# Reordering the start of the second image's token path: the second image's embedding copy moves from VectorE to ScalarE, the low-half split and normalise become their own stages, and one bias load is issued later

A Trainium2 kernel in raw Bass, reviewed for correctness before it was run.

## The reference

~~~python
import numpy as np
import jax
import jax.numpy as jnp
def _softmax(x, axis=-1):
    return jax.nn.softmax(x, axis=axis)
def _gelu(x):
    return jax.nn.gelu(x, approximate=True)
def _silu(x):
    return jax.nn.silu(x)
def _sigmoid(x):
    return jax.nn.sigmoid(x)
def _layernorm(x, axis=-1, eps=1e-05):
    m = jnp.mean(x, axis=axis, keepdims=True)
    v = jnp.var(x, axis=axis, keepdims=True)
    return (x - m) / jnp.sqrt(v + eps)
def _scatter_add(tgt, idx, src, axis=0):
    return tgt.at[idx].add(src)
def _segment_sum(src, seg, n):
    return jax.ops.segment_sum(src, seg, n)
kernel_name = 'mk_vit_tower_d1_tok_img768_r4_dde462'
def setup_inputs(seed: int=0):
    np.random.seed(seed)
    _w = jnp.asarray
    def _rec_inputs():
        import jax
        import jax.numpy as jnp
        _rk = jax.random.key(seed)
        x = -0.00040386 + 0.999972 * jax.random.normal(jax.random.fold_in(_rk, 1), (2, 3, 64, 64), jnp.float32)
        return x
    x = _rec_inputs()
    def _L0_tok_setup():
        import jax, jax.numpy as jnp
        import numpy as np
        PATCH = 4
        SHIFT = PATCH // 2
        EMBED = 192
        PATCH_DIM = 3 * 3 * PATCH * PATCH
        key = jax.random.key(seed)
        k1, k2 = jax.random.split(key)
        x = jax.random.normal(k1, (64, 3, 64, 64), dtype=jnp.float32)
        ln_gamma = jnp.ones((PATCH_DIM,), dtype=jnp.float32)
        ln_beta = jnp.zeros((PATCH_DIM,), dtype=jnp.float32)
        W = jax.random.normal(k2, (PATCH_DIM, EMBED), dtype=jnp.float32) * 0.02
        b = jnp.zeros((EMBED,), dtype=jnp.float32)
        return {'x': x, 'ln_gamma': ln_gamma, 'ln_beta': ln_beta, 'W': W, 'b': b}
    _L0_tok_all = _L0_tok_setup()
    _L0_tok_in = {k: v for k, v in _L0_tok_all.items() if k in ('ln_gamma', 'ln_beta', 'W', 'b')}
    del _L0_tok_all
    def _L0_attn_setup():
        import jax, jax.numpy as jnp
        import numpy as np
        B, S, D, H = (8, 256, 192, 12)
        HS = D // H
        key = jax.random.key(seed)
        k1, k2, k3 = jax.random.split(key, 3)
        x = jax.random.normal(k1, (B, S, D), dtype=jnp.float32)
        W_attn = jax.random.normal(k2, (D, 3 * H * HS), dtype=jnp.float32) * 0.02
        b_attn = jnp.zeros((3 * H * HS,), dtype=jnp.float32)
        W_proj = jax.random.normal(k3, (H * HS, D), dtype=jnp.float32) * 0.02
        b_proj = jnp.zeros((D,), dtype=jnp.float32)
        return {'x': x, 'W_attn': W_attn, 'b_attn': b_attn, 'W_proj': W_proj, 'b_proj': b_proj}
    _L0_attn_all = _L0_attn_setup()
    _L0_attn_in = {k: v for k, v in _L0_attn_all.items() if k in ('W_attn', 'b_attn', 'W_proj', 'b_proj')}
    del _L0_attn_all
    def _L0_ffn_setup():
        import jax, jax.numpy as jnp
        import numpy as np
        DIM = 192
        HIDDEN = 192
        NUM_EXPERTS = 4
        B, S = (16, 512)
        key = jax.random.key(seed)
        ks = jax.random.split(key, 7)
        sd = 1.0 / np.sqrt(DIM)
        sh = 1.0 / np.sqrt(HIDDEN)
        return {'x': jax.random.normal(ks[0], (B, S, DIM), dtype=jnp.float32), 'router_w': jax.random.uniform(ks[1], (DIM, NUM_EXPERTS), jnp.float32, -sd, sd), 'router_b': jax.random.uniform(ks[2], (NUM_EXPERTS,), jnp.float32, -sd, sd), 'w1': jax.random.uniform(ks[3], (NUM_EXPERTS, DIM, HIDDEN), jnp.float32, -sd, sd), 'b1': jax.random.uniform(ks[4], (NUM_EXPERTS, HIDDEN), jnp.float32, -sd, sd), 'w2': jax.random.uniform(ks[5], (NUM_EXPERTS, HIDDEN, DIM), jnp.float32, -sd, sd), 'b2': jax.random.uniform(ks[6], (NUM_EXPERTS, DIM), jnp.float32, -sd, sd)}
    _L0_ffn_all = _L0_ffn_setup()
    _L0_ffn_in = {k: v for k, v in _L0_ffn_all.items() if k in ('router_w', 'router_b', 'w1', 'b1', 'w2', 'b2')}
    del _L0_ffn_all
    return {'x': x, 'L0_tok_ln_gamma': _L0_tok_in['ln_gamma'], 'L0_tok_ln_beta': _L0_tok_in['ln_beta'], 'L0_tok_W': _L0_tok_in['W'], 'L0_tok_b': _L0_tok_in['b'], 'L0_attn_W_attn': _L0_attn_in['W_attn'], 'L0_attn_b_attn': _L0_attn_in['b_attn'], 'L0_attn_W_proj': _L0_attn_in['W_proj'], 'L0_attn_b_proj': _L0_attn_in['b_proj'], 'L0_ffn_router_w': _L0_ffn_in['router_w'], 'L0_ffn_router_b': _L0_ffn_in['router_b'], 'L0_ffn_w1': _L0_ffn_in['w1'], 'L0_ffn_b1': _L0_ffn_in['b1'], 'L0_ffn_w2': _L0_ffn_in['w2'], 'L0_ffn_b2': _L0_ffn_in['b2']}
def reference(x, L0_tok_ln_gamma, L0_tok_ln_beta, L0_tok_W, L0_tok_b, L0_attn_W_attn, L0_attn_b_attn, L0_attn_W_proj, L0_attn_b_proj, L0_ffn_router_w, L0_ffn_router_b, L0_ffn_w1, L0_ffn_b1, L0_ffn_w2, L0_ffn_b2):
    import jax
    import jax.numpy as jnp
    def _L0_tok_ref(x, ln_gamma, ln_beta, W, b):
        import jax, jax.numpy as jnp
        import numpy as np
        PATCH = 4
        SHIFT = PATCH // 2
        EMBED = 192
        PATCH_DIM = 3 * 3 * PATCH * PATCH
        s = SHIFT
        p = PATCH
        xp = jnp.pad(x, ((0, 0), (0, 0), (s, s), (s, s)))
        x_up = xp[..., :-2 * s, s:-s]
        x_left = xp[..., s:-s, :-2 * s]
        out = jnp.concatenate([x, x_up, x_left], axis=1)
        B, C, H, Wd = out.shape
        h, w = (H // p, Wd // p)
        out = out.reshape(B, C, h, p, w, p).transpose(0, 2, 4, 3, 5, 1).reshape(B, h * w, p * p * C)
        mu = jnp.mean(out, axis=-1, keepdims=True)
        var = jnp.var(out, axis=-1, keepdims=True)
        out = (out - mu) * jax.lax.rsqrt(var + 1e-05) * ln_gamma + ln_beta
        return out @ W + b
    def _L0_attn_ref(x, W_attn, b_attn, W_proj, b_proj):
        import jax, jax.numpy as jnp
        import numpy as np
        B, S, D, H = (8, 256, 192, 12)
        HS = D // H
        b, s, d = x.shape
        qkv = (x @ W_attn + b_attn).reshape(b, s, 3, H, HS)
        q, k, v = (qkv[:, :, 0], qkv[:, :, 1], qkv[:, :, 2])
        scale = jnp.sqrt(jnp.asarray(HS, dtype=x.dtype))
        scores = jnp.einsum('bqhd,bkhd->bhqk', q, k) / scale
        causal = jnp.tril(jnp.ones((s, s), dtype=bool))
        scores = jnp.where(causal, scores, -jnp.inf)
        attn = jax.nn.softmax(scores, axis=-1)
        out = jnp.einsum('bhqk,bkhd->bqhd', attn, v).reshape(b, s, H * HS)
        return out @ W_proj + b_proj
    def _L0_ffn_ref(x, router_w, router_b, w1, b1, w2, b2):
        import jax, jax.numpy as jnp
        import numpy as np
        DIM = 192
        HIDDEN = 192
        NUM_EXPERTS = 4
        B, S = (16, 512)
        logits = jnp.einsum('bsd,de->bse', x, router_w) + router_b
        probs = jax.nn.softmax(logits, axis=-1)
        idx = jnp.argmax(probs, axis=-1)
        dispatch = jax.nn.one_hot(idx, NUM_EXPERTS, dtype=x.dtype)
        h = jnp.einsum('bsd,edh->besh', x, w1) + b1[None, :, None, :]
        h = jax.nn.gelu(h, approximate=False)
        y = jnp.einsum('besh,ehd->besd', h, w2) + b2[None, :, None, :]
        out = jnp.einsum('besd,bse->bsd', y, dispatch)
        out = out + x
        return out
    h = _L0_tok_ref(x, L0_tok_ln_gamma, L0_tok_ln_beta, L0_tok_W, L0_tok_b)
    h = h + _L0_attn_ref(_layernorm(h, axis=-1), L0_attn_W_attn, L0_attn_b_attn, L0_attn_W_proj, L0_attn_b_proj)
    h = h + _L0_ffn_ref(_layernorm(h, axis=-1), L0_ffn_router_w, L0_ffn_router_b, L0_ffn_w1, L0_ffn_b1, L0_ffn_w2, L0_ffn_b2)
    return h
_drawn_inputs = setup_inputs
def setup_inputs(seed=0):
    import zlib
    import numpy as np
    out = dict(_drawn_inputs(seed))
    spreads = {'L0_tok_ln_gamma': (1.0, 0.2),
     'L0_tok_ln_beta': (0.0, 0.1),
     'L0_tok_b': (0.0, 0.1),
     'L0_attn_b_attn': (0.0, 0.1),
     'L0_attn_b_proj': (0.0, 0.1)}
    factors = {'L0_ffn_b1': 4.78}
    for name, (base, spread) in spreads.items():
        noise = np.random.default_rng([zlib.crc32(name.encode()), seed]).standard_normal(out[name].shape)
        drawn = base * np.exp(spread * noise) if base else spread * noise
        out[name] = jnp.asarray(drawn.astype(out[name].dtype))
    for name, factor in factors.items():
        out[name] = (out[name] * factor).astype(out[name].dtype)
    return out
~~~

## The kernel before

This version passed the check below.

Parts that the change does not touch are left out, as marked.

~~~python
import concourse.bass as bass
from concourse import mybir
from contextlib import ExitStack
def vit_tower(nc, x, tok_gamma, tok_beta, tok_w, tok_b, w_attn, b_attn, w_proj, b_proj,
              router_w, router_b, w1, b1, w2, b2, out):
    fp32 = mybir.dt.float32
    fp32r = mybir.dt.float32r
    bf16 = mybir.dt.bfloat16
    ALU = mybir.AluOpType
    ACT = mybir.ActivationFunctionType
    AX = mybir.AxisListType
    P = 128
    B, C, IMG, _ = x.shape
    PATCH = 4
    SHIFT = PATCH // 2
    G = IMG // PATCH
    ROWS = C * PATCH
    KINDS = 3
    FK = ROWS * PATCH
    F = KINDS * FK
    FB = F - P
    D = tok_w.shape[1]
    DB = D - P
    S = G * G
    TPB = S // P
    NT = B * TPB
    TOK = B * S
    H = 12
    HS = D // H
    HG = 4
    NG = H // HG
    UNITS = B * NG
    PAIRS = H // 2
    SLOT = 4 * HS
    NE, HID = router_w.shape[1], w1.shape[2]
    NH = NE * HID
    HC = NH // P
    TOK_EPS = 1e-5
    EPS = 1e-5
    SCALE = float(HS) ** -0.5
    MASKED = -1e30
    START = (36,)
    FILL = {"tok_t": (0, 2, 0, 0), "tok": (0, 13, 0, 0), "x2_t": (0, 2)}
    STEADY = {("max_t", 0): (("pv", 0), 4),
              ("qkv", 3): (("pv", 0), 4), ("scores", 2): (("pv", 0), 4)}
    OFF = float(2 ** 30)
    ctx = ExitStack()
    with ctx:
        def sb(name, shape, dt=fp32):
            return ctx.enter_context(nc.sbuf_tensor(name, shape, dt))
        def sem(name):
            return ctx.enter_context(nc.semaphore(name))
# ... lines 53 to 75 left out
        projw = sb("projw", [P, NG, TPB, D])
        projb = sb("projb", [P, D])
        w2_sb = sb("w2_sb", [P, HC, D])
        b2_sb = sb("b2_sb", [NE, D])
# ... lines 80 to 95 left out
        mv = sb("mv", [P, NT, 2])
        var_eps = sb("var_eps", [P, NT])
        rstd = sb("rstd", [P, NT])
        xn = sb("xn", [P, NT, D])
        xs = sb("xs", [P, NT, 2, D], fp32r)
        xt = sb("xt", [P, 3, TOK], fp32r)
        ft_a = sb("ft_a", [P, TOK])
        ft_b = sb("ft_b", [FB + 1, TOK])
        h = sb("h", [P, NT, D])
        halves = sb("halves", [P, 2, 2 * H, 4, HS], fp32r)
        qk_t = sb("qk_t", [P, NG, 4, TOK], fp32r)
        v_aug = sb("v_aug", [P, NT, 2 * H + 1, HS])
        neg_max = sb("neg_max", [P, 2, TPB, HG])
        max_parts = sb("max_parts", [P, 2, TPB, 2, HG], bf16)
        max_t = sb("max_t", [2 * HG, 2, S], bf16)
        probs = sb("probs", [P, 2, HG * (S + P)])
        recip = sb("recip", [P, 2, P])
        ctx_t = sb("ctx_t", [P, B, NG, P])
        best = sb("best", [P, NT])
        tie = sb("tie", [P, NT, NE])
        onehot = sb("onehot", [P, NT, NE])
        onehot_t = sb("onehot_t", [NE, TOK], fp32r)
        others_t = sb("others_t", [NE + 2, TOK], fp32r)
        hidden = sb("hidden", [P, B, HC, S])
        skip = sb("skip", [P, NT, D])
        result = sb("result", [P, NT, D])
        big = [ctx.enter_context(nc.psum_tensor(f"big{i}", [P, 3 * 512], fp32)) for i in range(2)]
        small = [ctx.enter_context(nc.psum_tensor(f"small{i}", [P, 512], fp32)) for i in range(2)]
        ORDER = []
        ORDER += [(stage, int(n)) for stage, n in (use.split() for use in (
            "tok_t 0, tok_t 1, tok 0, tok 1, split 0, x2_t 0, x2_t 1, tok_t 2, tok_t 3, qkv 0, qkv 1, tok 2, tok 3,"
            "v 0, v 1, turn 0, split 1, turn 1,"
            "scores 0, x2_t 2, x2_t 3, qkv 2, v 2, max_t 0, weights 0, scores 1, expo 0, qkv 3, v 3, max_t 1, turn 2, scores 2, turn 3, pv 0, max_t 2, expo 1,"
            "scores 3, expo 2, pv 1, max_t 3, scores 4, expo 3, pv 2, max_t 4, scores 5, expo 4,"
            "proj 0, pv 3, max_t 5, expo 5, norm 0, split 2, pv 4, x3_t 0, pv 5, route 0, hidden 0, proj 1, more 0,"
            "onehot_t 0, more 1, mask 0, norm 1, split 3, y 0, x3_t 1, y 1, route 1, hidden 1, onehot_t 1,"
            "more 2, more 3, mask 1, y 2, y 3").split(","))]
        BIG = [use for use in ORDER if use[0] in ("qkv", "turn", "scores", "expo", "x3_t", "hidden")]
        def small_bank(use):
            if use[0] in ("tok_t", "tok", "x2_t", "y"):
                return use[1] % 2
            return int(use[0] == "pv" and use[1] < UNITS - 1 or use in (("route", 0), ("onehot_t", 0)))
        SMALL = [[use for use in ORDER if use not in BIG and use[0] not in ("v", "split", "weights", "norm", "more", "mask") and small_bank(use) == w]
                 for w in range(2)]
        def big_use(what):
            n = BIG.index(what)
            return n % 2, n // 2
        def small_use(what):
            w = 0 if what in SMALL[0] else 1
            return w, SMALL[w].index(what)
        img_in, up_in, zero_in = sem("img_in"), sem("up_in"), sem("zero_in")
        first_in = sem("first_in")
        pad_done = sem("pad_done")
        patches_done = sem("patches_done")
        tokens_in = [sem(f"tokens_in{t}") for t in range(NT)]
        tokw_in, qkvw_in, projw_in, rw_in = sem("tokw_in"), sem("qkvw_in"), sem("projw_in"), sem("rw_in")
        projb_in, h_biased = sem("projb_in"), sem("h_biased")
        w1_in, w2_in = sem("w1_in"), sem("w2_in")
        gb_in = sem("gb_in")
        consts = sem("consts")
        idents = sem("idents")
        ones_set = sem("ones_set")
        ftb_full, ftb_done = sem("ftb_full"), sem("ftb_done")
        stats_done, aggr_done = sem("stats_done"), sem("aggr_done")
        dve_step = sem("dve_step")
        pool_step = sem("pool_step")
        var_done = sem("var_done")
        rstd_done = sem("rstd_done")
        xn_done = sem("xn_done")
        ft_done, x2t_done, x3t_done = sem("ft_done"), sem("x2t_done"), sem("x3t_done")
        hi_done, lo_done = sem("hi_done"), sem("lo_done")
        turn_full = sem("turn_full")
        turned = [sem(f"turned{g}") for g in range(NG)]
# ... lines 169 to 189 left out
        small_full = [sem(f"small_full{i}") for i in range(2)]
        h_in, h_out, logit_in, max_done = sem("h_in"), sem("h_out"), sem("logit_in"), sem("max_done")
        warm_set, recip_done, proj_zero = sem("warm_set"), sem("recip_done"), sem("proj_zero")
        block = ctx.enter_context(nc.Block())
        def cols(t):
            return slice(P * t, P * t + P)
        def regroup(queue, t):
            i0 = B * (G // TPB) * (t % TPB) + t // TPB
            queue.dma_start(tokens[:, t, :],
                            patches[i0:i0 + B * (G // TPB) - 1:B, :, :]).then_inc(tokens_in[t], 16)
        def load_chunks(queue, dst, rows, done, blocks=1):
            for c, p0, r0, r1 in ((0, 0, 0, P), (1, 0, P, D), (1, DB, 0, DB), (2, 0, DB, D)):
                d = dst[p0:p0 + r1 - r0, c, :]
                if blocks > 1:
                    d = d.rearrange("d (e n) -> d e n", e=blocks)
                queue.dma_start(d, rows(slice(r0, r1))).then_inc(done, 16)
        @block.sync
        def _(sp):
            x_rows = x.rearrange("b c (i r) w -> b i c (r w)", r=PATCH)
            for b in range(B):
                sp.dma_start(img[b:B * G:B, :, :].rearrange("i (c r) w -> i c (r w)", c=C),
                             x_rows[b]).then_inc(img_in, 16)
            sp.dma_start(first_up[:, :, SHIFT:PATCH, :], x[:, :, 0:SHIFT, :]).then_inc(first_in, 16)
            planes = tok_w.rearrange("(q c) n -> c q n", c=F // 16)
            sp.dma_start(tokw_a[:], planes[0:P // 16]).then_inc(tokw_in, 16)
            sp.dma_start(tokw_b[0:FB, :], planes[P // 16:]).then_inc(tokw_in, 16)
            sp.wait_ge(patches_done, 4)
            for t in (0, 2):
                regroup(sp, t)
            sp.dma_start(tokw_b[FB:FB + 1, :], tok_b.rearrange("(a n) -> a n", a=1)).then_inc(tokw_in, 16)
            load_chunks(sp, qkvw, lambda r: w_attn[r], qkvw_in)
            sp.dma_start(projb[:], b_proj.rearrange("(a n) -> a n", a=1).to_broadcast([P, D])).then_inc(projb_in, 16)
            sp.wait_ge(bias_split, 1)
            for i in range(2):
                sp.dma_start(qkv_bias[i:i + 1, :].bitcast(fp32), bias_parts[:, i, 0:NB1].bitcast(fp32)).then_inc(bias_rows, 16)
                sp.dma_start(r_bias[i:i + 1, :].bitcast(fp32), bias_parts[0:NE, i, NB1 + NB2:].bitcast(fp32)).then_inc(bias_rows, 16)
            sp.wait_ge(proj_zero, 1)
            heads = w_proj.rearrange("(g j d) n -> j d g n", g=NG, j=HG)
            for j in range(HG):
                for i in range(TPB):
                    p0 = HS * (TPB * j + i)
                    sp.dma_start(projw[p0:p0 + HS, :, i, :], heads[j]).then_inc(projw_in, 16)
            load_chunks(sp, rw, lambda r: router_w[r], rw_in)
            w1_v = w1.rearrange("e d n -> d e n")
            load_chunks(sp, w1_sb, lambda r: w1_v[r], w1_in, NE)
            sp.dma_start(w2_sb[:], w2.rearrange("e n d -> (e n) d").rearrange("(c p) d -> p c d", p=P))\
                .then_inc(w2_in, 16)
            sp.dma_start(b2_sb[:], b2).then_inc(w2_in, 16)
            sp.wait_ge(hid_set, 1)
            for i in range(2):
                sp.dma_start(hid_rows[NE + i:NE + i + 1, :].bitcast(fp32),
                             bias_parts[:, i, NB1:NB1 + NB2].bitcast(fp32)).then_inc(hid_b1, 16)
            for t in range(NT):
                sp.wait_ge(result_done, t + 1)
                sp.dma_start(out[t // TPB, cols(t % TPB), :], result[:, t, :]).then_inc(out_done, 16)
            sp.wait_ge(out_done, 16 * NT)
        @block.gpsimd
        def _(pool):
            step = [0]
            def link(ins):
                step[0] += 1
                ins.then_inc(pool_step, 1)
                pool.wait_ge(pool_step, step[0])
            link(nc.gpsimd.memset(ident[:], 0.0))
            link(nc.gpsimd.affine_select(out=ident[:], in_=ident[:], compare_op=ALU.not_equal, fill=1.0,
                                         base=0, pattern=[[-1, P]], channel_multiplier=1))
            nc.gpsimd.tensor_copy(ident_b[:], ident[:]).then_inc(idents, 1)
# ... lines 257 to 263 left out
            pool.wait_ge(bias_zero, 1)
            with nc.allow_non_contiguous_dma(reason="small vectors"):
                pool.dma_start(bias_in[:, 0:NB1], b_attn.rearrange("(p c) -> p c", c=NB1)).then_inc(bias_loaded, 16)
                pool.dma_start(bias_in[:, NB1:NB1 + NB2],
# ... lines 268 to 293 left out
            def skips(b):
                pool.wait_ge(xn_done, 2 * NT + TPB * b + TPB)
                s = slice(TPB * b, TPB * b + TPB)
                nc.gpsimd.tensor_tensor(skip[:, s, :], h[:, s, :], xn[:, s, 0:D], ALU.add)\
                    .then_inc(skip_done, 1)
            def low_halves(lo, w, hi, c):
                return nc.gpsimd.tensor_tensor(lo[:, c, :], w[:, c, :], hi[:, c, :].bitcast(fp32), ALU.subtract)
            rstds(0)
            rstds(1)
            for stage, n in ORDER:
                if stage == "expo":
                    causal(n)
                if stage == "tok" and n % TPB == TPB - 1:
                    rstds(n // TPB)
                    if n < TPB:
                        pool.wait_ge(qkvw_hi_done, 1)
                        low_halves(qkvw_lo, qkvw, qkvw_hi, 0).then_inc(qkvw_lo_done, 1)
                if stage == "qkv" and n == 0:
                    link(nc.gpsimd.memset(expert_rows[:], 0.0))
                    ev = expert_rows[:].rearrange("e (f n) -> e f n", f=NE)
                    nc.gpsimd.affine_select(out=ev, in_=ev, compare_op=ALU.not_equal, fill=OFF, base=0,
                                            pattern=[[-1, NE], [0, HID]], channel_multiplier=1).then_inc(consts, 1)
                    for e in range(NE):
                        link(nc.gpsimd.memset(first_wins[:, :, e:e + 1], float(NE - e)))
                if stage == "weights":
                    pool.wait_ge(projb_in, 16)
                    for b in range(B):
                        pool.wait_ge(xn_done, NT + TPB * b + TPB)
                        s = slice(TPB * b, TPB * b + TPB)
                        nc.gpsimd.tensor_tensor(h[:, s, :], h[:, s, :], projb[:].unsqueeze(1).to_broadcast([P, TPB, D]),
                                                ALU.add).then_inc(h_biased, 1)
                    pool.wait_ge(weights_hi, 5)
# ... lines 326 to 334 left out
        def _(act):
            def affine_in(n, vec):
                planes = vec.rearrange("(q c a) -> c q a", c=F // 16, a=1)
                with nc.allow_non_contiguous_dma(reason="a small vector"):
                    act.dma_start(gb_a[:, n:n + 1], planes[0:P // 16]).then_inc(gb_in, 16)
                    act.dma_start(gb_b[0:FB, n:n + 1], planes[P // 16:]).then_inc(gb_in, 16)
# ... lines 341 to 349 left out
            nc.scalar.activation(first_act[:], warm[:, 0:1], ACT.Identity)
            def small_in(what):
                w, n = small_use(what)
                act.wait_ge(small_full[w], n + 1)
                return w
            def tok_turned(t):
                w = small_in(("tok_t", t))
                nc.scalar.activation(ft_a[:, cols(t)], small[w][:, 0:P], ACT.Identity, bias=gb_a[:, 1:2],
                                     scale=gb_a[:, 0:1]).then_inc(ft_done, 1)
            def turned_copy(t):
                w = small_in(("x2_t", t))
                nc.scalar.activation(xt[:, :, cols(t)], small[w][:, 0:3 * P].rearrange("p (c q) -> p c q", c=3),
                                     ACT.Copy).then_inc(x2t_done, 1)
            def x_high(n):
                for t in range(TPB * (n % B), TPB * (n % B) + TPB):
                    act.wait_ge(xn_done, NT * (1 + n // B) + t + 1)
                    nc.scalar.activation(xs[:, t, 0, :], xn[:, t, :], ACT.Copy).then_inc(xhi_done, 1)
            def split_high(t):
                a, n = big_use(("qkv", t))
                act.wait_ge(qk_full, t + 1)
                if t >= 2:
                    a2, n2 = big_use(("turn", t - 2))
                    act.wait_ge(big_full[a2], n2 + 1)
                q = big[a][:, 0:D].rearrange("p (n d) -> p n d", n=H)
                k = big[a][:, D:2 * D].rearrange("p (n d) -> p n d", n=H)
                nc.scalar.activation(halves[:, t % 2, 0:H, 0:2, :], q.unsqueeze(2).to_broadcast([P, H, 2, HS]),
                                     ACT.Copy).then_inc(hi_done, 1)
                nc.scalar.activation(halves[:, t % 2, H:2 * H, 0:4:2, :],
                                     k.unsqueeze(2).to_broadcast([P, H, 2, HS]), ACT.Copy).then_inc(hi_done, 1)
            def values_in(t):
                a, n = big_use(("qkv", t))
                act.wait_ge(big_full[a], n + 1)
                v = big[a][:, 512:512 + D].rearrange("p (n d) -> p n d", n=H)
                nc.scalar.activation(v_aug[:, t, 1:2 * H:2, :], v, ACT.Copy).then_inc(v_done, 1)
            def turned_halves(t):
                a, m = big_use(("turn", t))
                for g in (0, 2):
                    if g == 0:
# ... lines 388 to 390 left out
                    nc.scalar.activation(qk_t[:, g, :, cols(t)],
                                         big[a][:, 512 * g:512 * g + 512].rearrange("p (n q) -> p n q", n=4),
                                         ACT.Copy).then_inc(turned[g], 1)
            def max_rows(u):
                w = small_in(("max_t", u))
                if u >= 2:
                    a, n = big_use(("expo", u - 2))
                    act.wait_ge(big_full[a], n + 1)
                src = small[w][0:2 * HG, 0:P].bitcast(bf16)
                nc.scalar.activation(max_t[:, u % 2, :], src, ACT.Copy).then_inc(maxt_done, 1)
            def exps(u):
                a, n = big_use(("expo", u))
                act.wait_ge(big_full[a], n + 1)
                if u >= 2:
                    w, m = small_use(("pv", u - 2))
                    act.wait_ge(small_full[w], m + 1)
                nc.scalar.activation(probs[:, u % 2, :], big[a][:, :], ACT.Exp, scale=SCALE).then_inc(exp_done, 1)
            def gelu(b):
                a, _ = big_use(("hidden", b))
                for c in range(0, HC, 2):
                    act.wait_ge(hidden_full, (HC * b + c) // 2 + 1)
                    nc.scalar.activation(hidden[:, b, c:c + 2, :],
                                         big[a][:, S * c:S * (c + 2)].rearrange("p (c q) -> p c q", c=2),
                                         ACT.Gelu).then_inc(hidden_done, 1)
            def qkvw_high(c):
                nc.scalar.activation(qkvw_hi[:, c, :], qkvw[:, c, :], ACT.Copy).then_inc(qkvw_hi_done, 1)
            act.wait_ge(gb_in, 16 * 4)
            act.wait_ge(ones_set, 2)
            for stage, n in ORDER:
                if stage == "tok_t":
                    tok_turned(n)
                if (stage, n) == ("tok_t", 1):
                    act.wait_ge(qkvw_in, 16 * 4)
                    qkvw_high(0)
                    qkvw_high(1)
                if stage == "weights":
                    act.wait_ge(rw_in, 16 * 4)
                    nc.scalar.activation(rw_hi[:], rw[:], ACT.Copy).then_inc(weights_hi, 1)
                    act.wait_ge(w2_in, 16 * 2)
                    nc.scalar.activation(b2_hi[:], b2_sb[:], ACT.Copy).then_inc(weights_hi, 1)
                    act.wait_ge(w1_in, 16 * 4)
                    for c in range(3):
                        nc.scalar.activation(w1_hi[:, c, :], w1_sb[:, c, :], ACT.Copy).then_inc(weights_hi, 1)
                if stage == "split":
                    x_high(n)
                if (stage, n) == ("split", 0):
                    qkvw_high(2)
                if stage == "x2_t":
                    turned_copy(n)
                if stage == "qkv":
                    split_high(n)
                if stage == "v":
                    values_in(n)
                if stage == "turn":
                    turned_halves(n)
                if stage == "max_t":
                    max_rows(n)
                if stage == "expo":
                    exps(n)
                if stage == "x3_t":
                    a, m = big_use(("x3_t", n))
                    act.wait_ge(big_full[a], m + 1)
                    for i in range(TPB):
                        nc.scalar.activation(xt[:, :, cols(TPB * n + i)],
                                             big[a][:, 512 * i:512 * i + 3 * P].rearrange("p (c q) -> p c q", c=3),
                                             ACT.Copy).then_inc(x3t_done, 1)
                if stage == "mask":
                    gelu(n)
        @block.vector
        def _(dve):
            step = [0]
            def link(ins):
                step[0] += 1
                ins.then_inc(dve_step, 1)
                dve.wait_ge(dve_step, step[0])
            def small_in(what):
                w, n = small_use(what)
                dve.wait_ge(small_full[w], n + 1)
                return w
# ... lines 470 to 496 left out
            def variances(b, eps):
# ... lines 498 to 503 left out
                nc.vector.tensor_scalar(var_eps[:, ts[0]:ts[-1] + 1], mv[:, ts[0]:ts[-1] + 1, 1], eps, None,
                                        ALU.add).then_inc(var_done, 1)
            def normalise(src, b, width):
                n_rstd[0] += 1
                dve.wait_ge(rstd_done, n_rstd[0])
                for t in range(TPB * b, TPB * b + TPB):
                    nc.vector.tensor_scalar(xn[:, t, 0:width], src[:, t, :], mv[:, t, 0:1], rstd[:, t:t + 1],
                                            ALU.subtract, ALU.mult).then_inc(xn_done, 1)
            def split_low(t):
                a, _ = big_use(("qkv", t))
                dve.wait_ge(hi_done, 2 * t + 2)
                q = big[a][:, 0:D].rearrange("p (n d) -> p n d", n=H)
                k = big[a][:, D:2 * D].rearrange("p (n d) -> p n d", n=H)
                wide = [P, H, 2, HS]
                for x_, rows, slots in ((q, slice(0, H), slice(2, 4)), (k, slice(H, 2 * H), slice(1, 4, 2))):
                    nc.vector.tensor_tensor(
                        halves[:, t % 2, rows, slots, :], x_.unsqueeze(2).to_broadcast(wide),
                        halves[:, t % 2, rows, 0, :].bitcast(fp32).unsqueeze(2).to_broadcast(wide),
                        ALU.subtract).then_inc(lo_done, 1)
            def turned_halves(t):
                a, _ = big_use(("turn", t))
                dve.wait_ge(turn_full, 2 * t + 2)
                nc.vector.tensor_copy(qk_t[:, 1, :, cols(t)],
                                      big[a][:, 512:2 * 512].rearrange("p (n q) -> p n q", n=4)).then_inc(turned[1], 1)
            def maxima(u):
                a = big_in(("scores", u))
                if u >= 2:
                    w, n = small_use(("max_t", u - 2))
                    dve.wait_ge(small_full[w], n + 1)
                p = u % 2
# ... lines 534 to 543 left out
            def context(u):
                w = small_in(("pv", u))
                nc.vector.reciprocal(recip[:, u % 2, :], small[w][:, P:2 * P]).then_inc(recip_done, 1)
                dve.wait_ge(recip_done, u + 1)
                nc.vector.tensor_tensor(ctx_t[:, u // NG, u % NG, :], small[w][:, 0:P], recip[:, u % 2, :],
                                        ALU.mult).then_inc(pv_out, 1)
            def attention_out(b):
                w = small_in(("proj", b))
                dve.wait_ge(h_biased, b + 1)
                s = slice(TPB * b, TPB * b + TPB)
                nc.vector.tensor_tensor(h[:, s, :], small[w][:, 0:TPB * D].rearrange("p (t d) -> p t d", t=TPB),
                                        h[:, s, :], ALU.add).then_inc(h_out, 1)
                dve.wait_ge(h_out, b + 1)
                for t in (TPB * b, TPB * b + 1):
                    nc.vector.bn_stats(stats[:, t, :], h[:, t, :]).then_inc(stats_done, 1)
            def route(b):
                w = small_in(("route", b))
                s = slice(TPB * b, TPB * b + TPB)
                logit = small[w][:, 0:TPB * NE].rearrange("p (t e) -> p t e", t=TPB)
                top = best[:, s].unsqueeze(2).to_broadcast([P, TPB, NE])
                link(nc.vector.tensor_reduce(best[:, s], logit, AX.X, ALU.max))
                nc.vector.tensor_tensor(tie[:, s, :], logit, top, ALU.is_equal).then_inc(logit_in, 1)
# ... lines 566 to 570 left out
            def onehot_rows(b):
                w = small_in(("onehot_t", b))
                s = slice(S * b, S * b + S)
                dve.wait_ge(others_set, 1)
                nc.vector.tensor_scalar(others_t[0:NE, s], small[w][0:NE, 0:S], 1.0, None,
                                        ALU.subtract).then_inc(onehott_done, 1)
                nc.vector.tensor_copy(onehot_t[:, s], small[w][0:NE, 0:S]).then_inc(onehott_done, 1)
            def last_sum(t):
                w = small_in(("y", t))
                dve.wait_ge(skip_done, t // TPB + 1)
                nc.vector.tensor_tensor(result[:, t, :], small[w][:, 0:D], skip[:, t, :],
                                        ALU.add).then_inc(result_done, 1)
            nc.vector.memset(v_aug[:, :, 0:2 * H + 1:2, :], 0.0).then_inc(ones_set, 1)
            dve.wait_ge(bias_loaded, 16 * 3)
            nc.vector.tensor_copy(bias_parts[:, 0, :], bias_in[:]).then_inc(bias_hi, 1)
            dve.wait_ge(bias_hi, 1)
            nc.vector.tensor_tensor(bias_parts[:, 1, :], bias_in[:], bias_parts[:, 0, :].bitcast(fp32),
                                    ALU.subtract).then_inc(bias_split, 1)
            nc.vector.memset(ones_r[:].bitcast(fp32), 1.0).then_inc(ones_set, 1)
            def tok_turned(t):
                dve.wait_ge(gb_in, 16 * 4)
                dve.wait_ge(ones_set, 1)
                dve.wait_ge(ftb_full, t + 1)
                nc.vector.tensor_scalar(ft_b[0:FB, cols(t)], big[1][0:FB, 512 * (t % 2):512 * (t % 2) + P],
                                        gb_b[:, 0:1], gb_b[:, 1:2], ALU.mult, ALU.add).then_inc(ftb_done, 1)
            for b in range(B):
                for t in (TPB * b, TPB * b + 1):
                    dve.wait_ge(tokens_in[t], 16)
                    nc.vector.bn_stats(stats[:, t, :], tokens[:, t, :]).then_inc(stats_done, 1)
                variances(b, TOK_EPS)
                if b == 0:
                    normalise(tokens, b, F)
            for stage, n in ORDER:
                if stage == "tok":
                    w = small_in(("tok", n))
                    nc.vector.bn_stats(stats[:, n, :], small[w][:, 0:D]).then_inc(stats_done, 1)
                if stage == "proj":
                    attention_out(n)
                if stage == "tok" and n % TPB == TPB - 1:
                    variances(n // TPB, EPS)
                    for t in (n - 1, n):
                        w, _ = small_use(("tok", t))
                        nc.vector.tensor_copy(h[:, t, :], small[w][:, 0:D]).then_inc(h_in, 1)
                    dve.wait_ge(h_in, n + 1)
                    normalise(h, n // TPB, D)
                if stage == "proj":
                    variances(n, EPS)
                if stage == "tok_t":
                    tok_turned(n)
                if (stage, n) == ("tok_t", 1):
                    normalise(tokens, 1, F)
                if stage == "norm":
                    normalise(h, n, D)
                if stage == "split":
                    for t in range(TPB * (n % B), TPB * (n % B) + TPB):
                        dve.wait_ge(xhi_done, NT * (n // B) + t + 1)
                        nc.vector.tensor_tensor(xs[:, t, 1, :], xn[:, t, :], xs[:, t, 0, :].bitcast(fp32),
                                                ALU.subtract).then_inc(xlo_done, 1)
                    if n == 0:
                        dve.wait_ge(qkvw_hi_done, 2)
                        nc.vector.tensor_tensor(qkvw_lo[:, 1, :], qkvw[:, 1, :], qkvw_hi[:, 1, :].bitcast(fp32),
                                                ALU.subtract).then_inc(qkvw_lo_rest, 1)
                if (stage, n) == ("turn", 3):
                    nc.vector.memset(others_t[:].bitcast(fp32), 1.0).then_inc(others_set, 1)
                    dve.wait_ge(consts, 4)
                    nc.vector.tensor_copy(hid_rows[:], expert_rows[:]).then_inc(hid_set, 1)
                if stage == "qkv":
                    split_low(n)
                if stage == "turn":
                    turned_halves(n)
                if stage == "scores":
                    maxima(n)
                if stage == "pv":
                    context(n)
                if stage == "route":
                    route(n)
                if stage == "onehot_t":
                    onehot_rows(n)
                if stage == "y":
                    last_sum(n)
        @block.tensor
        def _(pe):
            def read_by(what):
                stage, n = what
                return {
                    "tok_t": (ft_done, n + 1), "tok": (h_in, n + 1), "x2_t": (x2t_done, n + 1),
                    "qkv": (lo_done, 2 * n + 2), "turn": (turned[0], n + 1),
                    "scores": (max_done, 2 * n + 2), "max_t": (maxt_done, n + 1),
                    "expo": (exp_done, n + 1), "pv": (pv_out, n + 1),
                    "proj": (h_out, n + 1),
                    "x3_t": (x3t_done, 2 * n + 2), "route": (logit_in, n + 1),
                    "onehot_t": (onehott_done, 2 * n + 2), "hidden": (hidden_done, HC // 2 * (n + 1)),
                    "y": (result_done, n + 1),
                }[stage]
            def ready(what):
                w, n = small_use(what)
                if n:
                    pe.wait_ge(*read_by(SMALL[w][n - 1]))
                return w
            def big_ready(what):
                a, n = big_use(what)
                if n:
                    last = BIG[2 * (n - 1) + a]
                    pe.wait_ge(*read_by(last))
                    if last[0] == "qkv":
                        pe.wait_ge(v_done, last[1] + 1)
                    if last[0] == "turn":
                        pe.wait_ge(turned[1], last[1] + 1)
                        pe.wait_ge(turned[2], last[1] + 1)
# ... lines 680 to 682 left out
            def turn_tokens(t):
                w = ready(("tok_t", t))
                nc.tensor.transpose(small[w][:, 0:P], xn[:, t, 0:P], ident[:]).then_inc(small_full[w], 1)
                if t >= 2:
                    pe.wait_ge(ftb_done, t - 1)
                nc.tensor.transpose(big[1][0:FB, 512 * (t % 2):512 * (t % 2) + P], xn[:, t, P:F], ident[:])\
                    .then_inc(ftb_full, 1)
            def turn_rows(o, t):
# ... lines 691 to 697 left out
            def rows_out(what, xa, xb, wa, wb, width):
                w = ready(what)
                t = what[1]
                mm(small[w][:, 0:width], xa[:, cols(t)], wa, stop=False)
                mm(small[w][:, 0:width], xb[:, cols(t)], wb, start=False).then_inc(small_full[w], 1)
            def qkv(t, o, c0, c1):
                a, _ = big_use(("qkv", t))
                mm(big[a][:, o:o + c1 - c0], ones_r[:], qkv_bias[:, c0:c1], stop=False)
                for n, (k, w) in enumerate(products(c0, c1, qkvw_hi, qkvw_lo)):
                    if t == 0 and n == 3:
                        pe.wait_ge(qkvw_lo_done, 1)
                        pe.wait_ge(qkvw_lo_rest, 1)
                    last = mm(big[a][:, o:o + c1 - c0], xt[:, k, cols(t)], w, start=False, stop=(n == 4))
                return last
            def turn_halves(t):
                a = big_ready(("turn", t))
                pe.wait_ge(lo_done, 2 * t + 2)
                pe.wait_ge(hi_done, 2 * t + 2)
# ... lines 716 to 724 left out
            def qk(hd, which, b, c0, c1):
                r = SLOT * (hd % 2)
                return qk_t[r:r + SLOT, hd // HG, 2 * which + hd % HG // 2, S * b + c0:S * b + c1]
            def scores(u):
                a = big_ready(("scores", u))
                b, g = u // NG, u % NG
                areas = [(big[a][:, 0:512].rearrange("p (g k) -> p g k", g=2), S, P),
                         (big[a][:, 512:1024].rearrange("p (g k) -> p g k", g=2), S, P),
                         (big[a][:, 1024:1536].rearrange("p (g k) -> p g k", g=HG), P, 0)]
                for area, width, q0 in areas:
                    mm(area[:, :, width - P:width], ident_b[:],
                       later[:].unsqueeze(1).to_broadcast([P, 512 // width, P]), skip_group_check=True)
                pe.wait_ge(turned[g], TPB * (b + 1))
                for n, k0, odd in ((2, 0, 0), (0, 0, 0), (1, 0, 1), (2, 2, 1)):
# ... lines 739 to 835 left out
            for stage, n in ORDER:
# ... lines 837 to 851 left out
                if stage == "x2_t":
                    w = ready(("x2_t", n))
                    pe.wait_ge(xlo_done, n + 1)
                    turn_rows(small[w], n).then_inc(small_full[w], 1)
                    if n < TPB:
                        keep_warm(FILL["x2_t"][n])
                if stage == "qkv":
# ... lines 859 to 863 left out
                    pe.wait_ge(x2t_done, n + 1)
                    qkv(n, 0, 0, 2 * D).then_inc(qk_full, 1)
                if stage == "v":
                    a, _ = big_use(("qkv", n))
                    qkv(n, 512, 2 * D, 3 * D).then_inc(big_full[a], 1)
                if stage == "turn":
                    turn_halves(n)
# ... lines 871 to 923 left out
_INS = ['x', 'L0_tok_ln_gamma', 'L0_tok_ln_beta', 'L0_tok_W', 'L0_tok_b', 'L0_attn_W_attn', 'L0_attn_b_attn',
        'L0_attn_W_proj', 'L0_attn_b_proj', 'L0_ffn_router_w', 'L0_ffn_router_b', 'L0_ffn_w1', 'L0_ffn_b1',
        'L0_ffn_w2', 'L0_ffn_b2']
def kernel(**inputs):
# ... lines 928 to 933 left out
    for name in _INS:
        a = _np.ascontiguousarray(inputs[name])
        arrays[f"in_{name}_dram"] = a
        args.append(nc.dram_tensor(f"in_{name}_dram", a.shape, _mybir.dt.from_np(a.dtype), kind="ExternalInput").ap())
    out = nc.dram_tensor("out_dram", (2, 256, 192), _mybir.dt.float32, kind="ExternalOutput").ap()
# ... lines 939 to 942 left out
~~~

## The change

The change shortens the stretch in which VectorE holds up the first attention scores. For the second image, ScalarE copies the embedded tokens out of PSUM into `h` while VectorE takes their statistics. VectorE can then fill the wait for the reciprocal deviations with `split_low(0)` before it normalises in the new `xn 1` stage. `qkv 1` follows `tok 2` and `tok 3` on TensorE, `split 1` moves behind `turn 1`, and the `projb` load is queued behind the small bias rows that are needed sooner.

~~~diff
--- before.py
+++ after.py
@@ -122,11 +122,11 @@
         big = [ctx.enter_context(nc.psum_tensor(f"big{i}", [P, 3 * 512], fp32)) for i in range(2)]
         small = [ctx.enter_context(nc.psum_tensor(f"small{i}", [P, 512], fp32)) for i in range(2)]
         ORDER = []
         ORDER += [(stage, int(n)) for stage, n in (use.split() for use in (
-            "tok_t 0, tok_t 1, tok 0, tok 1, split 0, x2_t 0, x2_t 1, tok_t 2, tok_t 3, qkv 0, qkv 1, tok 2, tok 3,"
-            "v 0, v 1, turn 0, split 1, turn 1,"
-            "scores 0, x2_t 2, x2_t 3, qkv 2, v 2, max_t 0, weights 0, scores 1, expo 0, qkv 3, v 3, max_t 1, turn 2, scores 2, turn 3, pv 0, max_t 2, expo 1,"
+            "tok_t 0, tok_t 1, tok 0, tok 1, split 0, x2_t 0, x2_t 1, tok_t 2, tok_t 3, qkv 0, tok 2, tok 3, low 0, xn 1, qkv 1, v 0, low 1,"
+            "v 1, turn 0, turn 1, split 1,"
+            "scores 0, x2_t 2, x2_t 3, qkv 2, low 2, v 2, max_t 0, weights 0, scores 1, expo 0, qkv 3, low 3, v 3, max_t 1, turn 2, scores 2, turn 3, pv 0, max_t 2, expo 1,"
             "scores 3, expo 2, pv 1, max_t 3, scores 4, expo 3, pv 2, max_t 4, scores 5, expo 4,"
             "proj 0, pv 3, max_t 5, expo 5, norm 0, split 2, pv 4, x3_t 0, pv 5, route 0, hidden 0, proj 1, more 0,"
             "onehot_t 0, more 1, mask 0, norm 1, split 3, y 0, x3_t 1, y 1, route 1, hidden 1, onehot_t 1,"
             "more 2, more 3, mask 1, y 2, y 3").split(","))]
@@ -134,9 +134,9 @@
         def small_bank(use):
             if use[0] in ("tok_t", "tok", "x2_t", "y"):
                 return use[1] % 2
             return int(use[0] == "pv" and use[1] < UNITS - 1 or use in (("route", 0), ("onehot_t", 0)))
-        SMALL = [[use for use in ORDER if use not in BIG and use[0] not in ("v", "split", "weights", "norm", "more", "mask") and small_bank(use) == w]
+        SMALL = [[use for use in ORDER if use not in BIG and use[0] not in ("v", "low", "xn", "split", "weights", "norm", "more", "mask") and small_bank(use) == w]
                  for w in range(2)]
         def big_use(what):
             n = BIG.index(what)
             return n % 2, n // 2
@@ -217,13 +217,13 @@
             for t in (0, 2):
                 regroup(sp, t)
             sp.dma_start(tokw_b[FB:FB + 1, :], tok_b.rearrange("(a n) -> a n", a=1)).then_inc(tokw_in, 16)
             load_chunks(sp, qkvw, lambda r: w_attn[r], qkvw_in)
-            sp.dma_start(projb[:], b_proj.rearrange("(a n) -> a n", a=1).to_broadcast([P, D])).then_inc(projb_in, 16)
             sp.wait_ge(bias_split, 1)
             for i in range(2):
                 sp.dma_start(qkv_bias[i:i + 1, :].bitcast(fp32), bias_parts[:, i, 0:NB1].bitcast(fp32)).then_inc(bias_rows, 16)
                 sp.dma_start(r_bias[i:i + 1, :].bitcast(fp32), bias_parts[0:NE, i, NB1 + NB2:].bitcast(fp32)).then_inc(bias_rows, 16)
+            sp.dma_start(projb[:], b_proj.rearrange("(a n) -> a n", a=1).to_broadcast([P, D])).then_inc(projb_in, 16)
             sp.wait_ge(proj_zero, 1)
             heads = w_proj.rearrange("(g j d) n -> j d g n", g=NG, j=HG)
             for j in range(HG):
                 for i in range(TPB):
@@ -434,8 +434,11 @@
                 if stage == "split":
                     x_high(n)
                 if (stage, n) == ("split", 0):
                     qkvw_high(2)
+                if stage == "tok" and n >= TPB:
+                    w = small_in(("tok", n))
+                    nc.scalar.activation(h[:, n, :], small[w][:, 0:D], ACT.Copy).then_inc(h_in, 1)
                 if stage == "x2_t":
                     turned_copy(n)
                 if stage == "qkv":
                     split_high(n)
@@ -607,13 +610,17 @@
                 if stage == "proj":
                     attention_out(n)
                 if stage == "tok" and n % TPB == TPB - 1:
                     variances(n // TPB, EPS)
-                    for t in (n - 1, n):
-                        w, _ = small_use(("tok", t))
-                        nc.vector.tensor_copy(h[:, t, :], small[w][:, 0:D]).then_inc(h_in, 1)
-                    dve.wait_ge(h_in, n + 1)
-                    normalise(h, n // TPB, D)
+                    if n < TPB:
+                        for t in (n - 1, n):
+                            w, _ = small_use(("tok", t))
+                            nc.vector.tensor_copy(h[:, t, :], small[w][:, 0:D]).then_inc(h_in, 1)
+                        dve.wait_ge(h_in, n + 1)
+                        normalise(h, 0, D)
+                if stage == "xn":
+                    dve.wait_ge(h_in, TPB * (n + 1))
+                    normalise(h, n, D)
                 if stage == "proj":
                     variances(n, EPS)
                 if stage == "tok_t":
                     tok_turned(n)
@@ -633,9 +640,9 @@
                 if (stage, n) == ("turn", 3):
                     nc.vector.memset(others_t[:].bitcast(fp32), 1.0).then_inc(others_set, 1)
                     dve.wait_ge(consts, 4)
                     nc.vector.tensor_copy(hid_rows[:], expert_rows[:]).then_inc(hid_set, 1)
-                if stage == "qkv":
+                if stage == "low":
                     split_low(n)
                 if stage == "turn":
                     turned_halves(n)
                 if stage == "scores":
~~~

## The check

The check is the build for the chip, then a run in the instruction-level simulator with its race detector on. The run must end, and the outputs must be finite and agree with the reference within bounds. The ways it can end:

A. it passes
B. a data race: two accesses to the same memory (SBUF, PSUM or DRAM) that nothing orders, a PSUM bank conflict among them
C. a semaphore race: a wait that different increments can meet, or an increment or clear that is not ordered with a wait and can change what the wait sees
D. deadlock or hang: instructions wait on each other for ever, whether the build finds the cycle, the simulator stops, or the run times out
E. NaN or inf turns up in an output or on the way
F. wrong values: finite, but they differ from the reference by more than the check allows
G. a read of memory that was never written or still holds another tile's data, or an access out of bounds
H. the build refuses the kernel: no space, an operand or instruction that the hardware rules do not allow, or a check of the builder such as low-precision accumulation
I. the chip stops the program with an error

## The review, before the run

**Bank and slot order.** `BIG` still runs `qkv 0, qkv 1, turn 0, turn 1, scores 0, qkv 2, …`, so every `big_use` index is unchanged. `low` and `xn` are excluded from `SMALL`. `SMALL[0]` still begins `tok_t 0, tok 0, x2_t 0, tok_t 2, tok 2, x2_t 2`, and bank 1 begins in the same way with the odd tiles. ScalarE's `small_in(("tok", 2))` waits for `small_full[0] >= 5`, which is the right count.

**`h_in`, now raised by two engines.** VectorE raises it to 1 and 2, ScalarE to 3 and 4. ScalarE's third increment needs `tok 2` on TensorE. That follows `x2_t 0` and `x2_t 1`, which waited for `h_in >= 1` and `>= 2`. VectorE's own `h_in >= 2` wait precedes `normalise(h, 0, D)`, which leads through `xlo_done` to `x2_t 0`. No early wait can be met by a ScalarE increment.

**Reuse of the small banks after `tok 2` and `tok 3`.** `h_in` no longer shows that VectorE's `bn_stats` has finished reading. However, `x2_t` also runs `pe.wait_ge(xlo_done, n + 1)`. That increment follows statistics, variances, reciprocal deviation, `xn 1` and `split 1`, so TensorE's overwrite is ordered. Safe.

**`h`.** ScalarE writes `h[:, 2:4]`. VectorE reads it after `dve.wait_ge(h_in, TPB * (n + 1))`, which is 4. GpSimd adds `projb` after `xn_done >= 8`, which follows that read. Safe.

**`xn` and `rstd` counts.** The `normalise` calls keep their order (tokens 0, tokens 1, h 0, h 1), so `rstd_done` targets 1 to 4 are unchanged. `xn[:, 2:4]` is overwritten only after VectorE has seen `small_full` for `tok 3`, behind both transposes that read it. `x_high(1)` waits for `xn_done` 7 and 8, which `xn 1` supplies.

**Deadlock.**
- TensorE: `qkv 0, tok 2, tok 3, qkv 1, v 0, v 1, turn 0, turn 1, scores 0`.
- ScalarE: `split_high(0)`, two copies, `split_high(1)`, values, turns, `x_high(1)`.
- VectorE: statistics, `split_low(0)`, `xn 1`, `split_low(1)`, turns, `split 1`.

`turn 0` needs `lo_done >= 2` and `v_done >= 1`; `turn 1` needs 4 and 2. All are raised earlier on their engines, and no cycle appears. `scores 0` needs `turned[0] >= 2`, which no longer stands behind `split 1`.

**`projb`.** It keeps its own semaphore, and GpSimd still waits for `projb_in` at `weights`. The preceding `bias_split` wait does not depend on it.

**Numerics.** `ACT.Copy` from fp32 PSUM to fp32 SBUF keeps the value. Shapes match.

**The least trusted place: two engines reading one PSUM bank.** On `tok 2` and `tok 3`, VectorE runs `bn_stats(stats[:, n, :], small[w][:, 0:D])` and ScalarE runs `activation(h[:, n, :], small[w][:, 0:D], ACT.Copy)`. Both wait only for the same `small_full[w]` value, and neither waits for the other. Each `small` tensor is one 2 KiB bank and both reads cover all 128 partitions.

The Trainium skill's PSUM page says that two engines on one bank and quadrant at once collide, ScalarE read against VectorE read included. It adds that colliding readers mostly get wrong data.

Overlap is plausible. ScalarE first does two 384-element copies for `split_high(0)`, while TensorE goes straight on to `tok 2` and `tok 3`. ScalarE may therefore reach `tok 3` while VectorE is reading it.

In the code shown, the old kernel never lets this happen. `split_low` waits for `hi_done >= 2 * t + 2` before sharing bank 0 with ScalarE. `turned_halves` gives each engine separate banks, and `tok_turned` splits the work between `small` and `big[1]`. The old `h` copies ran on VectorE behind `bn_stats`. A ScalarE wait on `stats_done` would close the gap, and none is there.

The remaining doubt is whether the detector counts two reads as a bank conflict. If it looks only for a write in the pair, this version passes.

Chances: A 0.40, B 0.49, C 0.03, D 0.03, E 0.005, F 0.02, G 0.01, H 0.01, I 0.005.

Forecast: B

## The result

The version failed with a data race.

~~~text
PsumBankConflict: PSUM bank conflict (core 0): Activation READ(small0) and the earlier DVE READ(small0) both use PSUM bank 6, partitions 0-31, and nothing orders them: the earlier instruction is DVE instruction #44 and engine Activation is only synchronized with DVE instructions through #42. Two engines may not access one 2048-byte PSUM bank within the same 32-partition quadrant at the same time, reads included and whether or not their bytes overlap (here partitions 0-127 on DVE and 0-127 on Activation): the bank is one single-ported RAM per partition and the hardware does not arbitrate. On trn2 the NEFF runs to completion and NRT reports TRAINIUM_NC_ERROR_TYPE_PSUM_COLLISION (NRT_EXEC_COMPLETED_WITH_ERR, code 1004), a colliding read can return corrupted data and a colliding Activation or DVE write is mostly dropped; measured for every pairing of a PE write, an Activation read or write and a DVE read or write in one block, clean across quadrants and across banks. Order the two with a semaphore wait, or put them on different banks. (neuron-cc's scheduler fences such pairs, in a pass concourse does not run; Tile serializes the accesses to each PSUM bank.)
Prior Instruction I-433 : DVE BNStats wait:S[small_full0]>=5 out=[dt.float32@stats_set+12:[[24, 128], [1, 6]]] in=[dt.float32@small0_set:[[512, 128], [1, 192]]]  update:S[stats_done]++1
Current Instruction I-236 : ACT Activation wait:S[small_full0]>=5 out=[dt.float32@h_set+384:[[768, 128], [1, 192]]] in=[dt.float32@small0_set:[[512, 128], [1, 192]], 0, 1, 0] func=ActivationFunctionType.Copy  update:S[h_in]++1
~~~

## The repair

A later version passed the same check. Against the failing version:

~~~diff
--- before.py
+++ after.py
@@ -431,18 +431,19 @@
                     act.wait_ge(w1_in, 16 * 4)
                     for c in range(3):
                         nc.scalar.activation(w1_hi[:, c, :], w1_sb[:, c, :], ACT.Copy).then_inc(weights_hi, 1)
                 if stage == "split":
                     x_high(n)
                 if (stage, n) == ("split", 0):
                     qkvw_high(2)
                 if stage == "tok" and n >= TPB:
                     w = small_in(("tok", n))
+                    act.wait_ge(stats_done, NT + n + 1)
                     nc.scalar.activation(h[:, n, :], small[w][:, 0:D], ACT.Copy).then_inc(h_in, 1)
                 if stage == "x2_t":
                     turned_copy(n)
                 if stage == "qkv":
                     split_high(n)
                 if stage == "v":
                     values_in(n)
                 if stage == "turn":
                     turned_halves(n)
~~~

## Why

The fault is a pair of reads of one PSUM bank by two engines with nothing between them. In the `tok` stage VectorE runs `nc.vector.bn_stats(stats[:, n, :], small[w][:, 0:D])`. The change adds `nc.scalar.activation(h[:, n, :], small[w][:, 0:D], ACT.Copy).then_inc(h_in, 1)` on ScalarE for `n >= TPB`.

Before the change, the copies into `h` were `nc.vector.tensor_copy` calls on VectorE, after the statistics on the same engine. No second engine read the bank during that stage.

The message names the first such pair, and its offsets identify the trip. The BNStats output is at `stats_set+12`; with 6 values per tile that is tile 2. The Activation output is at `h_set+384`; with 192 values per tile that is also tile 2.

Tile 2 uses bank 0 of `small`. Its uses in `SMALL[0]` begin `tok_t 0, tok 0, x2_t 0, tok_t 2, tok 2`. `tok 2` is therefore the fifth, and both instructions carry `wait:S[small_full0]>=5`. That wait orders each reader after TensorE's write. It does not order the readers against each other.

The message says the same in its own terms: the DVE instruction is #44, and Activation is synchronised with DVE only through #42. The tensor occupies PSUM bank 6, after three banks for each of the two `big` tensors. Both reads cover partitions 0-127, so every quadrant is shared. The detector counts reads against reads and needs no overlapping bytes.

`tok 3` has the same two lines in the other `small` bank and the same missing order. The message does not report it, because it names one pair only.

The repair is one line: `act.wait_ge(stats_done, NT + n + 1)`. The counts fit. VectorE raises `stats_done` 4 times for the raw tokens, then once for each of `tok 0` to `tok 3`. The statistics of `tok 2` bring it to 7, and 4 + 2 + 1 = 7. Those of `tok 3` bring it to 8, and 4 + 3 + 1 = 8. All these increments come from VectorE in code order, so no later one can meet the wait early.

This cures the fault rather than silencing the check, because ScalarE's read now starts only after VectorE's read has completed. It also makes `h_in` at 3 and 4 a sign that both readers are done with the bank. TensorE's reuse through `read_by`, `"tok": (h_in, n + 1)`, then no longer has to lean on `xlo_done`.

The wait adds no cycle. VectorE's `bn_stats` for tile `n` itself waits only for `small_full` of that tile, which ScalarE waits for as well. In the code shown, what VectorE needs from ScalarE before that point (`xhi_done` and `qkvw_hi_done` among them) is raised by instructions that ScalarE issues before this copy, and the repaired version ran to its end.

The rest of the change stayed as it was in the version that passed: the new `low` and `xn` stages, the moved `split 1` and `qkv 1`, and the later `projb` load. None of it needed repair.

The message proves missing order. It does not show that the two reads overlapped in time in the simulated run.

## On a chip

Yes, wherever the two reads overlap in time: the Trainium skill's PSUM page reports ScalarE-read against VectorE-read on one bank and quadrant raising the collision error (status 1004) in all its runs, with colliding readers mostly getting wrong data. Here that could spoil the statistics or `h` for the second image. Whether these two reads would in fact overlap on a chip is not shown.

## The review in hindsight

The forecast was right, and so was the cause. The deciding step was "Both wait only for the same `small_full[w]` value, and neither waits for the other", joined with the rule that reads collide with reads. The tool printed exactly that wait on both instructions. The wait on `stats_done` that the review proposed is the repair that passed.

One weakness is in the odds. The review gave 0.40 to a pass because "the remaining doubt is whether the detector counts two reads as a bank conflict". The skill page it had just cited includes reads against reads, and the check names PSUM bank conflicts among its races, so less doubt was warranted.

The step on overlap, that ScalarE may reach `tok 3` while VectorE is reading it, bears on a chip but was not needed for the forecast. The detector asked only for missing order and reported `tok 2`.

## What to carry to other kernels

When an operation moves from one engine to another, look for every other reader or writer of its PSUM bank, since an order that came free from one engine's own sequence is lost. When two engines wait on the same producer semaphore, that wait orders them after the producer and not against each other. On PSUM that matters for two reads as well, per bank and 32-partition quadrant, even if their bytes differ. Make the second reader wait on a semaphore that the first reader raises on completion, and count its value over all earlier increments.
